# A change to a kernel

A Trainium2 kernel in raw Bass. Each change is traced through the code before it is run; then its result is given, and at the end why.

## The inputs

The reference program's inputs, by name, type and shape:

~~~text
r_feat_index: int32 [512, 39]
L0_rec_feat_value: float32 [512, 39]
L0_rec_emb_table: float32 [125000, 16]
L0_rec_linear_w: float32 [624, 1]
L0_rec_linear_b: float32 [1]
L0_rec_conv_w1: float32 [128, 39, 39]
L0_rec_conv_b1: float32 [128]
L0_rec_conv_w2: float32 [128, 64, 39]
L0_rec_conv_b2: float32 [128]
L0_rec_deep_w1: float32 [624, 400]
L0_rec_deep_b1: float32 [400]
L0_rec_bn_g1: float32 [400]
L0_rec_bn_b1: float32 [400]
L0_rec_deep_w2: float32 [400, 400]
L0_rec_deep_b2: float32 [400]
L0_rec_bn_g2: float32 [400]
L0_rec_bn_b2: float32 [400]
L0_rec_out_w: float32 [593, 1]
L0_rec_out_b: float32 [1]
~~~

## The kernel

This version passes the check below.

~~~python
import concourse.bass as bass
from concourse import mybir
from contextlib import ExitStack
BATCH, FIELDS, DIM, VOCAB = 512, 39, 16, 125000
H1, H2 = 128, 128
NEXT = H1 // 2
HIDDEN = 400
BN_EPS = 1e-5
ROWS = 64
BLOCKS = BATCH // ROWS
TOK = DIM * ROWS
BANK = 512
CHUNKS = TOK // BANK
HALF_F = (FIELDS + 1) // 2
FLAT_FIELDS = [7, 7, 6]
FLAT_ROWS = [DIM * n for n in FLAT_FIELDS]
FLAT_TILES = [(q, half, DIM * min(n, FIELDS - HALF_F * half - 7 * q))
              for half in range(2) for q, n in enumerate(FLAT_FIELDS)]
OFFSETS = [[3 * t + 1, 3 * t + 2, 3 * t + 3] for t in range(6)] + [[0, 19]]
L1_TILES = len(OFFSETS)
L2_PAIRS = FIELDS // 2
TAIL = L2_PAIRS
L2_TILES = L2_PAIRS + 1
HID_K = 100
HID_T = HIDDEN // HID_K
HIGH_AT = 64
STACK = HIGH_AT + FIELDS
STEADY_X = [0, 2, 7, 9, 12, 14, 17]
X_AT = {0: [4, 6, 8, 10, 15, 17, 19], 1: [0, 3, 9, 11, 13, 15, 17], BLOCKS - 2: [0, 2, 4, 6, 8, 10, 12], BLOCKS - 1: []}
P_AT = {0: [(21, 18), (24, TAIL)], BLOCKS - 3: [], BLOCKS - 2: [],
        BLOCKS - 1: [(1, TAIL), (3, 18), (5, 17), (7, 16), (9, 15), (11, 14), (13, 13), (15, 12)]}
STEADY_P = [(20, 18), (23, TAIL)]
T_AT = {0: 13, 1: 7}
STEADY_T = 5
DVE_LOW = {-1: [], 0: [24], BLOCKS - 3: [26], BLOCKS - 2: [26], BLOCKS - 1: [1]}
POOL_LOW = {-1: [], 0: [], BLOCKS - 3: [1, 3, 5, 8, 10, 12, 15, 17, 20, 22, 24],
            BLOCKS - 2: [1, 3, 5, 7, 9, 11, 13, 15, 17, 19, 21, 23, 25], BLOCKS - 1: [0, 2, 4, 6, 8, 10, 12, 14, 16]}
STEADY_DVE_LOW = [23]
STEADY_POOL_LOW = [1, 4, 6, 10, 13, 16, 19, 22]
def order_of(j):
    if j < 0:
        return [('x', 0, t) for t in range(L1_TILES)]
    xs, ps = X_AT.get(j, STEADY_X), dict(P_AT.get(j, STEADY_P))
    loaded = iter([t for t in range(L2_TILES) if t not in ps.values()])
    tiles = []
    for n in range((L1_TILES if j < BLOCKS - 1 else 0) + L2_TILES):
        if n in xs:
            tiles.append(('x', j + 1, xs.index(n)))
        elif n in ps:
            tiles.append(('p', j, ps[n]))
        else:
            tiles.append(('d', j, next(loaded)))
    return tiles
SEQ, AT, WHERE = [], {}, []
for _j in range(-1, BLOCKS):
    for _n, _tile in enumerate(order_of(_j)):
        AT[_j, _n] = len(SEQ)
        SEQ.append(_tile)
        WHERE.append((_j, _n))
INDEX = {tile: s for s, tile in enumerate(SEQ)}
LAST_X = [INDEX['x', j, L1_TILES - 1] for j in range(BLOCKS)]
FIRST_X = [INDEX['x', j, 0] for j in range(BLOCKS)]
L2_OF = [[s for s, tile in enumerate(SEQ) if tile[0] in 'pd' and tile[1] == j] for j in range(BLOCKS)]
RING, PLACED_RING, HIGH_RING, LOW_RING = 9, 3, 6, 5
DVE_SPLITS = [s for s, (j, n) in enumerate(WHERE) if n in DVE_LOW.get(j, STEADY_DVE_LOW)]
POOL_SPLITS = [s for s, (j, n) in enumerate(WHERE) if n in POOL_LOW.get(j, STEADY_POOL_LOW)]
SPLITS = sorted(DVE_SPLITS + POOL_SPLITS)
LOADED = [s for s, tile in enumerate(SEQ) if tile[0] == 'd']
PLACED = [s for s, tile in enumerate(SEQ) if tile[0] in 'xp']
COPIED = [s for s, tile in enumerate(SEQ) if tile[0] == 'p']
PUT2_FROM = 2 * min(t for kind, _, t in SEQ if kind == 'p')
assert all(s in DVE_SPLITS for s, tile in enumerate(SEQ) if tile[2] == TAIL)
assert not set(DVE_SPLITS) & set(POOL_SPLITS)
def rows_of(s):
    kind, _, t = SEQ[s]
    return FIELDS * len(OFFSETS[t]) if kind == 'x' else 128
def is_tail(s):
    return SEQ[s][0] != 'x' and SEQ[s][2] == TAIL
def build(nc, idx, emb, lin_w, lin_b, w1a, w1b, b1, w2, b2, dw1, db1, g1, be1, dw2, db2, g2, be2,
          ow_lin, ow_hi, ow_h2, ow_y, ob, out):
    F32, F32R, I32 = mybir.dt.float32, mybir.dt.float32r, mybir.dt.int32
    ALU, ACT, AX = mybir.AluOpType, mybir.ActivationFunctionType, mybir.AxisListType
    xs = nc.dram_tensor("xs_scratch", [BLOCKS * FIELDS, TOK], F32).ap()
    def xs_rows(row, n, row_stride):
        return bass.AP(xs.tensor, row * TOK, [[row_stride * TOK, n], [1, TOK]])
    ctx = ExitStack()
    with ctx:
        def sb(name, shape, dt=F32):
            return ctx.enter_context(nc.sbuf_tensor(name, shape, dt))
        def ps(name, shape, dt=F32):
            return ctx.enter_context(nc.psum_tensor(name, shape, dt))
        def sem(name):
            return ctx.enter_context(nc.semaphore(name))
        idx_raw = sb("idx_raw", [128, BLOCKS, HALF_F], I32)
        idx_wrap = sb("idx_wrap", [128, BLOCKS, HALF_F], F32)
        idx_all = sb("idx_all", [128, BLOCKS, HALF_F], I32)
        G = sb("G", [128, 2, HALF_F * DIM])
        ident = sb("ident", [128, 128])
        flatT = sb("flatT", [FLAT_ROWS[0], len(FLAT_FIELDS), 2, BATCH])
        xT = sb("xT", [FLAT_ROWS[0], len(FLAT_FIELDS), 2, ROWS])
        ring = sb("ring", [128, RING, TOK])
        placed = sb("placed", [128, PLACED_RING, TOK])
        zh = sb("zh", [128, HIGH_RING, TOK], F32R)
        zl = sb("zl", [128, LOW_RING, TOK], F32R)
        xa = sb("xa", [3 * FIELDS, 2, TOK])
        x2 = sb("x2", [STACK, TOK])
        stack = sb("stack", [STACK, 3, TOK], F32R)
        w1b_sb = ring[0:3 * FIELDS, 0, 0:L1_TILES * H1].rearrange("p (t o) -> p t o", t=L1_TILES)
        eye2 = sb("eye2", [STACK, 2 * FIELDS], F32R)
        put1 = sb("put1", [STACK, L1_TILES, 128], F32R)
        put2 = sb("put2", [STACK, 2 * L2_TILES - PUT2_FROM, NEXT], F32R)
        hi = sb("hi", [128, TOK])
        h2s = sb("h2s", [128, TOK])
        hi_sum = sb("hi_sum", [128, BATCH])
        h2_sum = sb("h2_sum", [128, BATCH])
        w2s = sb("w2s", [128, L2_TILES, H2])
        w1s = sb("w1s", [3 * FIELDS, L1_TILES, H1])
        w1h = sb("w1h", [3 * FIELDS, L1_TILES, H1], F32R)
        w1l = sb("w1l", [3 * FIELDS, L1_TILES, H1], F32R)
        w2h = sb("w2h", [128, L2_TILES, H2], F32R)
        w2l = sb("w2l", [128, L2_TILES, H2], F32R)
        b1_sb = sb("b1_sb", [H1, 1])
        b1_dup = sb("b1_dup", [128, 1])
        b2_sb = sb("b2_sb", [H2, 1])
        dw1_sb = sb("dw1_sb", [FLAT_ROWS[0], len(FLAT_TILES), HIDDEN + 1])
        vec = sb("vec", [HID_K, 6, HID_T])
        lb_sb = sb("lb_sb", [HID_K + 1, 1])
        def pre(t):
            return (x2[0:HID_K, :] if t < 2 else xa[0:HID_K, (BLOCKS - 2) % 2, :])[:, BATCH * (t % 2):BATCH * (t % 2 + 1)]
        flat_room = flatT[:, :, :, :].rearrange("p q h b -> p (q h b)")
        act = flat_room[0:HID_K + 1, 0:HID_T * BATCH].rearrange("p (t b) -> p t b", t=HID_T)
        dw2_rooms = [xa[0:HID_K, (BLOCKS - 1) % 2, 0:2 * HIDDEN].rearrange("p (t o) -> p t o", t=2),
                     flat_room[0:HID_K, HID_T * BATCH:HID_T * BATCH + 2 * HIDDEN].rearrange("p (t o) -> p t o", t=2)]
        stats = sb("stats", [HID_K, HID_T, 6])
        mv = sb("mv", [HID_K, HID_T, 2])
        bn = sb("bn", [HID_K, 8, HID_T])
        scale = sb("scale", [HID_K, 2, HID_T])
        shift = sb("shift", [HID_K, 2, HID_T])
        ow_hi_sb = sb("ow_hi_sb", [128, 1])
        ow_h2_sb = sb("ow_h2_sb", [H2, 1])
        ow_y_sb = sb("ow_y_sb", [HID_K + 1, HID_T])
        ob_sb = sb("ob_sb", [1, 1])
        res = sb("res", [1, BATCH])
        p_n = [ps("p_n0", [128, TOK]), ps("p_n1", [128, TOK])]
        p_h2 = ps("p_h2", [H2, TOK])
        p_x = ps("p_x", [128, TOK])
        s_idx = sem("s_idx")
        s_clamp = sem("s_clamp")
        s_w = sem("s_w")
        s_small = sem("s_small")
        s_ident = sem("s_ident")
        s_gather = [sem("s_gather0"), sem("s_gather1")]
        s_zero = sem("s_zero")
        s_sym = sem("s_sym")
        s_eye = sem("s_eye")
        s_put = sem("s_put")
        s_wh = sem("s_wh")
        s_wl = sem("s_wl")
        s_tp = sem("s_tp")
        s_x = sem("s_x")
        s_te = sem("s_te")
        s_xs = sem("s_xs")
        s_x2 = sem("s_x2")
        s_xa = sem("s_xa")
        s_high_x = sem("s_high_x")
        s_low_x = sem("s_low_x")
        s_load = [sem(f"s_load{r}") for r in range(RING)]
        s_place = sem("s_place")
        s_copy = sem("s_copy")
        s_z = sem("s_z")
        s_zh = sem("s_zh")
        s_low_dve = sem("s_low_dve")
        s_low_pool = sem("s_low_pool")
        s_mm = sem("s_mm")
        s_n = sem("s_n")
        s_hi = sem("s_hi")
        s_dup = sem("s_dup")
        s_hi_sum = sem("s_hi_sum")
        s_h2 = sem("s_h2")
        s_h2_sum = sem("s_h2_sum")
        s_deep = sem("s_deep")
        s_pre = sem("s_pre")
        s_bn = sem("s_bn")
        s_eps = sem("s_eps")
        s_root = sem("s_root")
        s_coef = sem("s_coef")
        s_act = sem("s_act")
        s_lin = sem("s_lin")
        s_dw2 = sem("s_dw2")
        s_acc = sem("s_acc")
        s_res = sem("s_res")
        s_out = sem("s_out")
        s_past = sem("s_past")
        def own_wait(eng, semaphore, value):
            eng.wait_ge(semaphore, value)
            eng.sem_inc(s_past, 1)
        def z_of(s):
            if SEQ[s][0] == 'd':
                return ring[0:rows_of(s), LOADED.index(s) % RING, :]
            return placed[0:rows_of(s), PLACED.index(s) % PLACED_RING, :]
        def high_of(s):
            return zh[0:rows_of(s), SPLITS.index(s) % HIGH_RING, :]
        def low_of(s):
            return zl[0:rows_of(s), SPLITS.index(s) % LOW_RING, :]
        def wait_low_room(eng, s):
            if SPLITS.index(s) >= LOW_RING:
                own_wait(eng, s_mm, SPLITS[SPLITS.index(s) - LOW_RING] + 1)
        def room_of_t(b):
            return p_n[1] if b == 1 else p_x
        def wait_used(eng, s):
            if s in DVE_SPLITS:
                own_wait(eng, s_low_dve, DVE_SPLITS.index(s) + 1)
            elif s in POOL_SPLITS:
                own_wait(eng, s_low_pool, POOL_SPLITS.index(s) + 1)
            else:
                own_wait(eng, s_mm, s + 1)
        block = ctx.enter_context(nc.Block())
        weight_parts = [(w1h[:, 0:6, :], w1l[:, 0:6, :], w1s[:, 0:6, :]),
                        (w1h[0:78, 6, :], w1l[0:78, 6, :], w1s[0:78, 6, :]),
                        (w2h[:, :, :], w2l[:, :, :], w2s[:, :, :])]
        XS_PARTS = [(0, None, 7), (1, None, 7), (2, 0, 6), (2, 1, 5)]
        XS_LANDED = 16 * len(XS_PARTS)
        XA_LANDED, X2_LANDED = 16 * 3, 16 * 2
        SMALL = 16 * (4 + 2 * len(FLAT_TILES) + 6 + 6)
        LOW_BEHIND, COPY_AHEAD = 2, 3
        S5, S6, S7 = BLOCKS - 3, BLOCKS - 2, BLOCKS - 1
        T_PE, T_ACT = {1: (-1, 3)}, {1: (-1, 3)}
        for b in range(2, BLOCKS):
            t_at = T_AT.get(b - 2, STEADY_T)
            T_PE[b], T_ACT[b] = (b - 2, t_at - 4), (b - 2, t_at)
        XA_ACT = {b: (at[0], at[1] + 5) for b, at in T_ACT.items()}
        HIGH_X_ACT = {b: (at[0], at[1] + 13) for b, at in T_ACT.items()}
        LOW_X_POOL = {b: (at[0], at[1] + 14) for b, at in T_ACT.items()}
        XA_ACT[1], HIGH_X_ACT[1] = (-1, 3), (-1, 6)
        LOW_X_DVE = (0, 0)
        HI_ACT, DUP_ACT, N_ACT = {}, {}, {}
        for b in range(1, BLOCKS):
            j, n = WHERE[LAST_X[b]]
            HI_ACT[b], DUP_ACT[b], N_ACT[b] = (j, n + 3), (j, n + 4), (j, n + 5)
        H2_ACT = {b: (b + 1, 2) for b in range(BLOCKS - 1)}
        HI_SUM = {b: (at[0], at[1] + 2) for b, at in N_ACT.items()}
        HI_SUM[0] = (0, 3)
        H2_SUM = {b: (b + 1, 5) for b in range(BLOCKS - 1)}
        DEEP1_AT = [(S5, 13), (S5, 17), (S6, 13), (S6, 17)]
        BIAS1_AT = [(S5, 20), (S5, 24), (S6, 20), (S6, 23)]
        STAT1_AT = [(S5, 22), (S5, 26), (S6, 22), (S6, 25)]
        EPS1_AT, ROOT1_AT, COEF1_AT, ACT1_AT = (S6, 25), (S6, 24), (S6, 26), (S6, 26)
        DEEP2_AT = [(S7, 1), (S7, 3), (S7, 5), (S7, 7)]
        BIAS2_AT = [(S7, 5), (S7, 7), (S7, 9), (S7, 11)]
        STAT2_AT = [(S7, 6), (S7, 8), (S7, 10), (S7, 12)]
        EPS2_AT, ROOT2_AT, COEF2_AT, ACT2_AT = (S7, 12), (S7, 12), (S7, 13), (S7, 14)
        DW2_AT = [(S6, 14), (S6, 23)]
        TOTAL_AT = (S7, 15)
        GATHERS = {}
        for b in range(3, BLOCKS):
            for f in range(HALF_F):
                GATHERS.setdefault((b - 3, 2 + 23 * f // HALF_F), []).append((b, f))
        def works_at(s, *works):
            return [work for (j, n), work in works if AT[j, 0] + n == s]
        def each(table, work):
            return [(at, lambda b=b: work(b)) for b, at in (table.items() if isinstance(table, dict) else enumerate(table))]
        def scratch_write(eng, b, parts):
            for q, half, fields in parts:
                halves = 2 if half is None else 1
                half = half or 0
                row = b * FIELDS + 7 * q + HALF_F * half
                dst = bass.AP(xs.tensor, row * TOK, [[ROWS, DIM * fields], [HALF_F * TOK, halves], [1, ROWS]])
                eng.dma_start(dst, xT[0:DIM * fields, q, half:half + halves, :]).then_inc(s_xs, 16)
        def load_x(eng, b):
            for at in (0, HIGH_AT):
                eng.dma_start(x2[at:at + FIELDS, :], xs_rows(b * FIELDS, FIELDS, 1)).then_inc(s_x2, 16)
            for g in range(3):
                eng.dma_start(xa[FIELDS * g:FIELDS * (g + 1), b % 2, :], xs_rows(b * FIELDS, FIELDS, 1)).then_inc(s_xa, 16)
        @block.sync
        def _(sp):
            sp.dma_start(idx_raw[:, :, :], idx).then_inc(s_idx, 16)
            sp.dma_start(w1s[:, 0:6, :], w1a[:, 0:6, :]).then_inc(s_w, 16)
            sp.dma_start(w1s[0:78, 6, :], w1a[0:78, 6, :]).then_inc(s_w, 16)
            sp.dma_start(w1b_sb[:, 0:6, :], w1b[:, 0:6, :]).then_inc(s_w, 16)
            sp.dma_start(w1b_sb[FIELDS:2 * FIELDS, 6, :], w1b[FIELDS:2 * FIELDS, 6, :]).then_inc(s_w, 16)
            sp.dma_start(w2s[:, 0:L2_PAIRS, :], w2[0:128 * L2_PAIRS, :].rearrange("(t p) o -> p t o", p=128)).then_inc(s_w, 16)
            for half in range(2):
                sp.dma_start(w2s[NEXT * half:NEXT * (half + 1), TAIL, :], w2[128 * L2_PAIRS:, :]).then_inc(s_w, 16)
            sp.dma_start(b1_sb[:, :], b1).then_inc(s_small, 16)
            for half in range(2):
                sp.dma_start(b1_dup[NEXT * half:NEXT * (half + 1), :], b1[0:NEXT, :]).then_inc(s_small, 16)
            sp.dma_start(b2_sb[:, :], b2).then_inc(s_small, 16)
            row = 0
            for n, (_, _, r) in enumerate(FLAT_TILES):
                sp.dma_start(dw1_sb[0:r, n, 0:HIDDEN], dw1[row:row + r, :]).then_inc(s_small, 16)
                sp.dma_start(dw1_sb[0:r, n, HIDDEN:], lin_w[row:row + r, :]).then_inc(s_small, 16)
                row += r
            for n, v in enumerate((db1, g1, be1, db2, g2, be2)):
                sp.dma_start(vec[:, n, :], v).then_inc(s_small, 16)
            sp.wait_ge(s_zero, 4)
            for dst, src in ((lb_sb[HID_K:, :], lin_b), (ow_y_sb[HID_K:, HID_T - 1:], ow_lin),
                             (ow_y_sb[0:HID_K, :], ow_y), (ow_h2_sb[:, :], ow_h2), (ob_sb[:, :], ob)):
                sp.dma_start(dst, src).then_inc(s_small, 16)
            sp.dma_start(ow_hi_sb[NEXT:128, :], ow_hi).then_inc(s_small, 16)
            own_wait(sp, s_x, len(FLAT_ROWS))
            scratch_write(sp, 0, XS_PARTS[2:])
            own_wait(sp, s_xs, XS_LANDED)
            load_x(sp, 0)
            for m, s in enumerate(LOADED):
                _, j, t = SEQ[s]
                if s == L2_OF[j][0] or LOADED[m - 1] < L2_OF[j][0]:
                    own_wait(sp, s_xs, XS_LANDED * (j + 1))
                if m == 0:
                    own_wait(sp, s_sym, 2)
                if m >= RING:
                    wait_used(sp, LOADED[m - RING])
                for half in range(2):
                    sp.dma_start(ring[NEXT * half:NEXT * (half + 1), m % RING, :],
                                 xs_rows(j * FIELDS + min(2 * t + half, FIELDS - 1), NEXT, 0)).then_inc(s_load[m % RING], 16)
            sp.wait_ge(s_res, 1)
            sp.dma_start(out.rearrange("b o -> o b"), res[:, :]).then_inc(s_out, 16)
            sp.wait_ge(s_out, 16)
        @block.gpsimd
        def _(pool):
            def gather(b, f):
                nc.gpsimd.indirect_dma_start(
                    G[:, b % 2, DIM * f:DIM * (f + 1)], None, emb[:, :],
                    bass.IndirectOffsetOnAxis(idx_all[:, b, f:f + 1], 0)).then_inc(s_gather[b % 2], 16)
            def low_x(b):
                own_wait(pool, s_high_x, b + 1)
                nc.gpsimd.tensor_tensor(stack[0:FIELDS, b % 3, :], x2[0:FIELDS, :], stack[0:FIELDS, b % 3, :].bitcast(F32),
                                        ALU.subtract).then_inc(s_low_x, 1)
            def low_part(s):
                wait_low_room(pool, s)
                own_wait(pool, s_zh, SPLITS.index(s) + 1)
                nc.gpsimd.tensor_tensor(low_of(s), z_of(s), high_of(s).bitcast(F32), ALU.subtract).then_inc(s_low_pool, 1)
            nc.gpsimd.memset(ident[:, :], 0.0).then_inc(s_ident, 1)
            pool.wait_ge(s_ident, 1)
            nc.gpsimd.affine_select(out=ident[:, :], in_=ident[:, :], compare_op=ALU.not_equal, fill=1.0,
                                    base=0, pattern=[[-1, 128]], channel_multiplier=1).then_inc(s_ident, 1)
            pool.wait_ge(s_clamp, 3)
            for b in range(2):
                for f in range(HALF_F):
                    gather(b, f)
            own_wait(pool, s_tp, 1)
            for f in range(HALF_F):
                gather(2, f)
            works = each({b: at for b, at in LOW_X_POOL.items() if b > 1}, low_x)
            for s, (j, n) in enumerate(WHERE):
                if s in POOL_SPLITS:
                    low_part(s)
                for b, f in GATHERS.get((j, n), []):
                    if f == 0:
                        own_wait(pool, s_tp, b - 1)
                    gather(b, f)
                for work in works_at(s, *works):
                    work()
        @block.vector
        def _(dve):
            dve.wait_ge(s_idx, 16)
            nc.vector.tensor_scalar(idx_wrap[:, :, :], idx_raw[:, :, :], 0.0, float(VOCAB), ALU.is_lt, ALU.mult).then_inc(s_clamp, 1)
            dve.wait_ge(s_clamp, 1)
            nc.vector.tensor_tensor(idx_wrap[:, :, :], idx_wrap[:, :, :], idx_raw[:, :, :], ALU.add).then_inc(s_clamp, 1)
            dve.wait_ge(s_clamp, 2)
            nc.vector.tensor_scalar(idx_all[:, :, :], idx_wrap[:, :, :], 0.0, float(VOCAB - 1), ALU.max, ALU.min).then_inc(s_clamp, 1)
            nc.vector.memset(w1b_sb[0:FIELDS, 6, :], 0.0).then_inc(s_zero, 1)
            nc.vector.memset(lb_sb[96:, :], 0.0).then_inc(s_zero, 1)
            nc.vector.memset(x2[:, :], 0.0).then_inc(s_zero, 1)
            nc.vector.memset(put1[:, :, :].bitcast(F32), 0.0).then_inc(s_zero, 1)
            dve.wait_ge(s_zero, 4)
            dve.wait_ge(s_ident, 2)
            for copy in range(2):
                nc.vector.tensor_copy(eye2[0:HIGH_AT, FIELDS * copy:FIELDS * (copy + 1)], ident[0:HIGH_AT, 0:FIELDS]).then_inc(s_eye, 1)
                nc.vector.tensor_copy(eye2[HIGH_AT:, FIELDS * copy:FIELDS * (copy + 1)], ident[HIGH_AT:STACK, HIGH_AT:STACK]).then_inc(s_eye, 1)
            dve.wait_ge(s_eye, 4)
            one = eye2[:, :].bitcast(F32)
            for t, offs in enumerate(OFFSETS):
                for g, off in enumerate(offs):
                    nc.vector.tensor_copy(put1[:, t, FIELDS * g:FIELDS * (g + 1)], one[:, off:off + FIELDS]).then_inc(s_put, 1)
            for f in range(PUT2_FROM, 2 * L2_TILES):
                nc.vector.tensor_copy(put2[:, f - PUT2_FROM, :], one[:, min(f, FIELDS - 1):min(f, FIELDS - 1) + 1].to_broadcast([STACK, NEXT])).then_inc(s_put, 1)
            dve.wait_ge(s_w, 7 * 16)
            nc.vector.tensor_tensor(w1s[:, 0:6, :], w1s[:, 0:6, :], w1b_sb[:, 0:6, :], ALU.add).then_inc(s_sym, 1)
            nc.vector.tensor_tensor(w1s[0:78, 6, :], w1s[0:78, 6, :], w1b_sb[0:78, 6, :], ALU.add).then_inc(s_sym, 1)
            dve.wait_ge(s_wh, 1)
            dve.wait_ge(s_sym, 2)
            for high, low, whole in weight_parts:
                last = nc.vector.tensor_tensor(low, whole, high.bitcast(F32), ALU.subtract)
            last.then_inc(s_wl, 1)
            def low_part(s):
                if is_tail(s):
                    dve.wait_ge(s_zh, SPLITS.index(s) + 1)
                    nc.vector.tensor_tensor(high_of(s)[NEXT:128, :], z_of(s)[NEXT:128, :], high_of(s)[NEXT:128, :].bitcast(F32),
                                            ALU.subtract).then_inc(s_low_dve, 1)
                else:
                    wait_low_room(dve, s)
                    dve.wait_ge(s_zh, SPLITS.index(s) + 1)
                    nc.vector.tensor_tensor(low_of(s), z_of(s), high_of(s).bitcast(F32), ALU.subtract).then_inc(s_low_dve, 1)
            def low_x(b):
                dve.wait_ge(s_high_x, b + 1)
                nc.vector.tensor_tensor(stack[0:FIELDS, b, :], x2[0:FIELDS, :], stack[0:FIELDS, b, :].bitcast(F32),
                                        ALU.subtract).then_inc(s_low_x, 1)
            def product(s):
                kind, b, t = SEQ[s]
                r = rows_of(s)
                if kind == 'd':
                    m = LOADED.index(s)
                    dve.wait_ge(s_load[m % RING], 32 * (m // RING + 1))
                    x = z_of(s)
                elif kind == 'p':
                    dve.wait_ge(s_copy, COPIED.index(s) + 1)
                    x = z_of(s)
                else:
                    a = PLACED.index(s)
                    if a >= PLACED_RING:
                        wait_used(dve, PLACED[a - PLACED_RING])
                    dve.wait_ge(s_place, a + 1)
                    x = (p_h2 if s < L1_TILES and a % 2 else p_x)[0:r, :]
                if kind == 'x':
                    dve.wait_ge(s_xa, XA_LANDED * (b + 1))
                    by = xa[0:r, b % 2, :]
                else:
                    dve.wait_ge(s_n, b + 1)
                    by = p_n[b % 2][:, :]
                nc.vector.tensor_tensor(z_of(s), by, x, ALU.mult).then_inc(s_z, 1)
            def sum_d(dst, src, b):
                return nc.vector.tensor_reduce(dst[:, ROWS * b:ROWS * (b + 1)],
                                               src.rearrange("p (d b) -> p b d", d=DIM), AX.X, ALU.add)
            def sum_h2(b):
                dve.wait_ge(s_h2, b + 1)
                sum_d(h2_sum[:, :], h2s[:, :], b).then_inc(s_h2_sum, 1)
            def sum_hi(b):
                dve.wait_ge(s_hi, b + 1)
                sum_d(hi_sum[NEXT:128, :], hi[NEXT:128, :], b).then_inc(s_hi_sum, 1)
            count = [0]
            def chain(ins):
                count[0] += 1
                ins.then_inc(s_bn, 1)
                dve.wait_ge(s_bn, count[0])
            def statistics(layer, t):
                dve.wait_ge(s_pre, layer * HID_T + t + 1)
                chain(nc.vector.bn_stats(stats[:, t, :], pre(t)))
                chain(nc.vector.bn_aggr(mv[:, t, :], stats[:, t, :]))
            def add_eps(layer):
                nc.vector.tensor_scalar(bn[:, 0, :], mv[:, :, 1], BN_EPS, None, ALU.add).then_inc(s_eps, 1)
            def coefficients(layer):
                dve.wait_ge(s_root, layer + 1)
                chain(nc.vector.reciprocal(bn[:, 2, :], bn[:, 1, :]))
                chain(nc.vector.tensor_tensor(bn[:, 3, :], bn[:, 0, :], bn[:, 2, :], ALU.mult))
                chain(nc.vector.tensor_tensor(bn[:, 4, :], bn[:, 3, :], bn[:, 1, :], ALU.add))
                chain(nc.vector.tensor_scalar(bn[:, 5, :], bn[:, 4, :], 0.5, None, ALU.mult))
                chain(nc.vector.reciprocal(bn[:, 6, :], bn[:, 5, :]))
                chain(nc.vector.tensor_tensor(scale[:, layer, :], bn[:, 6, :], vec[:, 3 * layer + 1, :], ALU.mult))
                chain(nc.vector.tensor_tensor(bn[:, 7, :], mv[:, :, 0], scale[:, layer, :], ALU.mult))
                nc.vector.tensor_tensor(shift[:, layer, :], vec[:, 3 * layer + 2, :], bn[:, 7, :], ALU.subtract).then_inc(s_coef, 1)
            works = [(LOW_X_DVE, lambda: low_x(1))] + each(HI_SUM, sum_hi) + each(H2_SUM, sum_h2)
            works += each(STAT1_AT, lambda t: statistics(0, t)) + each(STAT2_AT, lambda t: statistics(1, t))
            works += [(EPS1_AT, lambda: add_eps(0)), (COEF1_AT, lambda: (dve.wait_ge(s_small, SMALL), coefficients(0)))]
            works += [(EPS2_AT, lambda: add_eps(1)), (COEF2_AT, lambda: coefficients(1))]
            low_x(0)
            for s in range(len(SEQ)):
                product(s)
                if s - LOW_BEHIND in DVE_SPLITS:
                    low_part(s - LOW_BEHIND)
                for work in works_at(s, *works):
                    work()
            for s in range(len(SEQ) - LOW_BEHIND, len(SEQ)):
                if s in DVE_SPLITS:
                    low_part(s)
            sum_h2(BLOCKS - 1)
        @block.tensor
        def _(pe):
            def transposes(b):
                own_wait(pe, s_gather[b % 2], 16 * HALF_F * (b // 2 + 1))
                if b >= 2:
                    room_in_p_x(('t', b))
                for q, r in enumerate(FLAT_ROWS):
                    last = nc.tensor.transpose(room_of_t(b)[0:r, 128 * q:128 * (q + 1)],
                                               G[:, b % 2, FLAT_ROWS[0] * q:FLAT_ROWS[0] * q + r], ident[:, :])
                last.then_inc(s_tp, 1)
            user = [('t', 0)]
            def room_in_p_x(by):
                what, n = user[0]
                if what == 't':
                    pe.wait_ge(s_te, n + 1)
                elif what == 'tile' and n in COPIED:
                    pe.wait_ge(s_copy, COPIED.index(n) + 1)
                elif what == 'tile':
                    pe.wait_ge(s_z, n + 1)
                else:
                    pe.wait_ge(s_pre, n + 1)
                    if n == HID_T - 1:
                        pe.wait_ge(s_lin, 1)
                user[0] = by
            def place(s):
                kind, b, t = SEQ[s]
                a = PLACED.index(s)
                if kind == 'x' and t == 0:
                    pe.wait_ge(s_low_x, b + 1)
                acc = p_x
                if s < L1_TILES and a % 2:
                    acc = p_h2
                    if a >= 2:
                        pe.wait_ge(s_z, s - 1)
                elif s < L1_TILES and a:
                    pe.wait_ge(s_z, s - 1)
                    user[0] = ('tile', s)
                else:
                    room_in_p_x(('tile', s))
                put = put1[:, t, :] if kind == 'x' else put2[:, 2 * t - PUT2_FROM:2 * t - PUT2_FROM + 2, :].rearrange("p f c -> p (f c)")
                for c in range(CHUNKS):
                    last = nc.tensor.matmul(acc[:, BANK * c:BANK * (c + 1)], put, stack[:, b % 3, BANK * c:BANK * (c + 1)],
                                            start=True, stop=True)
                last.then_inc(s_place, 1)
            def contract(s):
                kind, b, t = SEQ[s]
                layer = 1 if kind == 'x' else 2
                r = rows_of(s)
                if layer == 1:
                    acc, first, final = p_n[b % 2], s == FIRST_X[b], s == LAST_X[b]
                    if first and b == 1:
                        pe.wait_ge(s_te, 2)
                    if first and b >= 2:
                        pe.wait_ge(s_z, L2_OF[b - 2][-1] + 1)
                else:
                    acc, first, final = p_h2, s == L2_OF[b][0], s == L2_OF[b][-1]
                    if first and b:
                        pe.wait_ge(s_h2, b)
                def mm(c, w, x, start=False, stop=False):
                    return nc.tensor.matmul(acc[:, BANK * c:BANK * (c + 1)], w, x[:, BANK * c:BANK * (c + 1)],
                                            start=start, stop=stop)
                if s not in SPLITS:
                    pe.wait_ge(s_z, s + 1)
                    w = (w1s if layer == 1 else w2s)[0:r, t, :]
                    for c in range(CHUNKS):
                        last = mm(c, w, z_of(s), first, final)
                else:
                    wh, wl = ((w1h, w1l) if layer == 1 else (w2h, w2l))
                    wh, wl = wh[0:r, t, :], wl[0:r, t, :]
                    high, low = high_of(s), low_of(s)
                    rest, count = (s_low_dve, DVE_SPLITS) if s in DVE_SPLITS else (s_low_pool, POOL_SPLITS)
                    if is_tail(s):
                        pe.wait_ge(rest, count.index(s) + 1)
                        for c in range(CHUNKS):
                            mm(c, wl, high, first)
                        for c in range(CHUNKS):
                            last = mm(c, wh, high, False, final)
                    else:
                        pe.wait_ge(s_zh, SPLITS.index(s) + 1)
                        for c in range(CHUNKS):
                            mm(c, wl, high, first)
                        for c in range(CHUNKS):
                            mm(c, wh, high)
                        pe.wait_ge(rest, count.index(s) + 1)
                        for c in range(CHUNKS):
                            last = mm(c, wh, low, False, final)
                last.then_inc(s_mm, 1)
            def deep(layer, t):
                n = layer * HID_T + t
                p_d = (p_x if layer == 0 else p_n[0])[:, BANK * (t % 2):BANK * (t % 2 + 1)]
                if n == 0:
                    pe.wait_ge(s_te, BLOCKS)
                    pe.wait_ge(s_small, SMALL)
                if layer == 0:
                    room_in_p_x(('deep', n))
                else:
                    pe.wait_ge(s_act, HID_T)
                    pe.wait_ge(s_lin, 1)
                    if t == 0:
                        pe.wait_ge(s_dw2, 32)
                        pe.wait_ge(s_z, L2_OF[BLOCKS - 2][-1] + 1)
                    if t >= 2:
                        pe.wait_ge(s_pre, n - 1)
                if layer == 0:
                    parts = [(dw1_sb[0:r, c, :], flatT[0:r, q, half, :]) for c, (q, half, r) in enumerate(FLAT_TILES)]
                else:
                    parts = [(dw2_rooms[c // 2][:, c % 2, :], act[0:HID_K, c, :]) for c in range(HID_T)]
                end = HIDDEN + 1 if n == HID_T - 1 else HID_K * (t + 1)
                for c, (w, x) in enumerate(parts):
                    last = nc.tensor.matmul(p_d[0:end - HID_K * t, :], w[:, HID_K * t:end], x,
                                            start=c == 0, stop=c == len(parts) - 1)
                last.then_inc(s_deep, 1)
            total = p_n[0][0:1, 0:BANK]
            def total_begin():
                pe.wait_ge(s_hi_sum, BLOCKS)
                pe.wait_ge(s_pre, 2 * HID_T)
                nc.tensor.matmul(total, ow_hi_sb[NEXT:128, :], hi_sum[NEXT:128, :], start=True, stop=False)
                pe.wait_ge(s_act, 2 * HID_T)
                for t in range(HID_T):
                    r = HID_K if t < HID_T - 1 else HID_K + 1
                    nc.tensor.matmul(total, ow_y_sb[0:r, t:t + 1], act[0:r, t, :], start=False, stop=False)
            pe.wait_ge(s_ident, 2)
            transposes(0)
            pe.wait_ge(s_put, sum(map(len, OFFSETS)) + 2 * L2_TILES - PUT2_FROM)
            for s in range(3):
                place(s)
            pe.wait_ge(s_wl, 1)
            place_after = {}
            free_at, transposed = 0, set()
            for s in PLACED[3:]:
                for b, (j, n) in T_PE.items():
                    if b > 1 and b not in transposed and AT[T_ACT[b]] < s:
                        transposed.add(b)
                        free_at = max(free_at, AT[j, 0] + n + 2)
                at = s - 3 if s < L1_TILES or s == FIRST_X[1] else max(free_at, s - 6, L1_TILES - 1)
                assert at <= s - 3
                place_after.setdefault(at, []).append(s)
                free_at = max(at, s - 5 if s in COPIED else s - 2)
            works = each(T_PE, transposes)
            works += each(DEEP1_AT, lambda t: deep(0, t)) + each(DEEP2_AT, lambda t: deep(1, t))
            works += [(TOTAL_AT, total_begin)]
            for s in range(len(SEQ)):
                contract(s)
                for work in works_at(s, *works):
                    work()
                for a in sorted(place_after.get(s, [])):
                    place(a)
            pe.wait_ge(s_h2_sum, BLOCKS)
            nc.tensor.matmul(total, ow_h2_sb[:, :], h2_sum[:, :], start=False, stop=True).then_inc(s_acc, 1)
        @block.scalar
        def _(sc):
            sc.wait_ge(s_sym, 2)
            for high, _, whole in weight_parts:
                last = nc.scalar.activation(high, whole, ACT.Copy)
            last.then_inc(s_wh, 1)
            def out_of_transposes(b):
                sc.wait_ge(s_tp, b + 1)
                for q, r in enumerate(FLAT_ROWS):
                    nc.scalar.activation(xT[0:r, q, :, :].rearrange("p a b -> p (a b)"), room_of_t(b)[0:r, 128 * q:128 * (q + 1)],
                                         ACT.Copy).then_inc(s_x, 1)
                for q, r in enumerate(FLAT_ROWS):
                    last = nc.scalar.activation(flatT[0:r, q, :, ROWS * b:ROWS * (b + 1)],
                                                room_of_t(b)[0:r, 128 * q:128 * (q + 1)].rearrange("p (a b) -> p a b", a=2), ACT.Copy)
                last.then_inc(s_te, 1)
                own_wait(sc, s_x, len(FLAT_ROWS) * (b + 1))
                scratch_write(nc.scalar, b, XS_PARTS if b else XS_PARTS[:2])
            def load_fields(b):
                own_wait(sc, s_xs, XS_LANDED * (b + 1))
                own_wait(sc, s_low_x, b)
                if b >= 2:
                    own_wait(sc, s_z, LAST_X[b - 2] + 1)
                load_x(nc.scalar, b)
            def load_dw2(part):
                if part == 0:
                    own_wait(sc, s_z, LAST_X[BLOCKS - 1] + 1)
                else:
                    own_wait(sc, s_deep, HID_T)
                nc.scalar.dma_start(dw2_rooms[part], dw2[2 * HID_K * part:2 * HID_K * (part + 1), :].rearrange(
                    "(t p) o -> p t o", p=HID_K)).then_inc(s_dw2, 16)
            def high_x(b):
                sc.wait_ge(s_x2, X2_LANDED * (b + 1))
                if b >= 3:
                    placed_by = [a for a, s in enumerate(PLACED) if SEQ[s][1] == b - 3][-1]
                    sc.wait_ge(s_place, placed_by + 1)
                nc.scalar.activation(stack[:, b % 3, :], x2[:, :], ACT.Copy).then_inc(s_high_x, 1)
            def high_part(s):
                q = SPLITS.index(s)
                sc.wait_ge(s_z, s + 1)
                if q >= HIGH_RING:
                    sc.wait_ge(s_mm, SPLITS[q - HIGH_RING] + 1)
                nc.scalar.activation(high_of(s), z_of(s), ACT.Copy).then_inc(s_zh, 1)
            def hi_out_of_l1(b):
                sc.wait_ge(s_mm, LAST_X[b] + 1)
                if b:
                    sc.wait_ge(s_hi_sum, b)
                nc.scalar.activation(hi[NEXT:128, :], p_n[b % 2][NEXT:128, :], ACT.Relu, bias=b1_sb[NEXT:128, :]).then_inc(s_hi, 1)
            def copy_fields(s):
                a = PLACED.index(s)
                if a >= PLACED_RING:
                    wait_used(sc, PLACED[a - PLACED_RING])
                sc.wait_ge(s_place, a + 1)
                nc.scalar.activation(z_of(s), p_x[:, :], ACT.Copy).then_inc(s_copy, 1)
            def second_n(b):
                sc.wait_ge(s_hi, b + 1)
                nc.scalar.activation(p_n[b % 2][NEXT:128, :], p_n[b % 2][0:NEXT, :], ACT.Relu,
                                     bias=b1_dup[NEXT:128, :]).then_inc(s_dup, 1)
            def first_n(b):
                sc.wait_ge(s_dup, b + 1)
                nc.scalar.activation(p_n[b % 2][0:NEXT, :], p_n[b % 2][0:NEXT, :], ACT.Relu,
                                     bias=b1_dup[0:NEXT, :]).then_inc(s_n, 1)
            def out_of_l2(b):
                sc.wait_ge(s_mm, L2_OF[b][-1] + 1)
                if b:
                    sc.wait_ge(s_h2_sum, b)
                nc.scalar.activation(h2s[:, :], p_h2[:, :], ACT.Relu, bias=b2_sb[:, :]).then_inc(s_h2, 1)
            def deep_bias(layer, t):
                n = layer * HID_T + t
                p_d = (p_x if layer == 0 else p_n[0])[:, BANK * (t % 2):BANK * (t % 2 + 1)]
                sc.wait_ge(s_deep, n + 1)
                if layer:
                    sc.wait_ge(s_act, HID_T)
                elif t < 2:
                    sc.wait_ge(s_low_x, BLOCKS)
                else:
                    sc.wait_ge(s_z, LAST_X[BLOCKS - 2] + 1)
                nc.scalar.activation(pre(t), p_d[0:HID_K, :], ACT.Identity, bias=vec[:, 3 * layer, t:t + 1]).then_inc(s_pre, 1)
                if n == HID_T - 1:
                    nc.scalar.activation(act[96:HID_K + 1, t, :], p_d[96:HID_K + 1, :], ACT.Identity,
                                         bias=lb_sb[96:, :]).then_inc(s_lin, 1)
            def deep_root(layer):
                sc.wait_ge(s_eps, layer + 1)
                nc.scalar.activation(bn[:, 1, :], bn[:, 0, :], ACT.Sqrt).then_inc(s_root, 1)
            def deep_act(layer):
                sc.wait_ge(s_coef, layer + 1)
                if layer:
                    sc.wait_ge(s_deep, 2 * HID_T)
                else:
                    sc.wait_ge(s_lin, 1)
                for t in range(HID_T):
                    nc.scalar.activation(act[0:HID_K, t, :], pre(t), ACT.Relu, bias=shift[:, layer, t:t + 1],
                                         scale=scale[:, layer, t:t + 1]).then_inc(s_act, 1)
            out_of_transposes(0)
            high_x(0)
            works = [((-1, 6), lambda: (sc.wait_ge(s_small, SMALL), hi_out_of_l1(0), second_n(0), first_n(0)))]
            works += each(T_ACT, out_of_transposes) + each(XA_ACT, load_fields) + each(HIGH_X_ACT, high_x)
            works += each(HI_ACT, hi_out_of_l1) + each(DUP_ACT, second_n) + each(N_ACT, first_n) + each(H2_ACT, out_of_l2)
            works += each(BIAS1_AT, lambda t: deep_bias(0, t)) + each(BIAS2_AT, lambda t: deep_bias(1, t))
            works += each(DW2_AT, load_dw2) + [(ROOT1_AT, lambda: deep_root(0)), (ACT1_AT, lambda: deep_act(0))]
            works += [(ROOT2_AT, lambda: deep_root(1)), (ACT2_AT, lambda: deep_act(1))]
            for s in range(len(SEQ)):
                if s in SPLITS:
                    high_part(s)
                for work in works_at(s, *works):
                    work()
                if s + COPY_AHEAD in COPIED:
                    copy_fields(s + COPY_AHEAD)
            out_of_l2(BLOCKS - 1)
            sc.wait_ge(s_acc, 1)
            nc.scalar.activation(res[:, :], p_n[0][0:1, 0:BANK], ACT.Identity, bias=ob_sb[:, :]).then_inc(s_res, 1)
def kernel(**inputs):
    import numpy as _np
    import concourse.bacc as _bacc
    from concourse import mybir as _mybir
    from concourse.bass_utils import run_bass_kernel_spmd as _run
    a = {k.replace("L0_rec_", ""): _np.asarray(v) for k, v in inputs.items()}
    w1 = a["conv_w1"]
    i = _np.arange(FIELDS)
    order = [k for tile in OFFSETS for k in tile]
    fwd = _np.concatenate([w1[:, i, (i + k) % FIELDS].T for k in order] + [w1[:, i, i].T])
    bwd = _np.concatenate([w1[:, (i + k) % FIELDS, i].T for k in order] + [w1[:, i, i].T])
    fields = _np.minimum(_np.arange(2 * HALF_F), FIELDS - 1).reshape(2, HALF_F)
    idx = a["r_feat_index"].reshape(BLOCKS, ROWS, FIELDS)[:, :, fields].transpose(2, 1, 0, 3).reshape(128, BLOCKS, HALF_F)
    def tiles(w):
        return w.reshape(L1_TILES, 3 * FIELDS, H1).transpose(1, 0, 2)
    def hidden(v):
        return v.reshape(HID_T, HID_K).T
    ow = a["out_w"]
    cuts = [0, 1, 1 + NEXT, 1 + NEXT + H2, 1 + NEXT + H2 + HIDDEN]
    ow_lin, ow_hi, ow_h2, ow_y = (ow[cuts[n]:cuts[n + 1]] for n in range(4))
    sent = {
        "idx": idx, "emb": a["emb_table"],
        "lin_w": a["linear_w"], "lin_b": a["linear_b"].reshape(1, 1),
        "w1a": tiles(fwd), "w1b": tiles(bwd), "b1": a["conv_b1"].reshape(H1, 1),
        "w2": a["conv_w2"].transpose(2, 1, 0).reshape(FIELDS * NEXT, H2), "b2": a["conv_b2"].reshape(H2, 1),
        "dw1": a["deep_w1"], "db1": hidden(a["deep_b1"]), "g1": hidden(a["bn_g1"]), "be1": hidden(a["bn_b1"]),
        "dw2": a["deep_w2"], "db2": hidden(a["deep_b2"]), "g2": hidden(a["bn_g2"]), "be2": hidden(a["bn_b2"]),
        "ow_lin": ow_lin, "ow_hi": ow_hi, "ow_h2": ow_h2, "ow_y": hidden(ow_y), "ob": a["out_b"].reshape(1, 1),
    }
    nc = _bacc.Bacc("TRN2", target_bir_lowering=False, num_devices=1)
    arrays, args = {}, []
    for name, v in sent.items():
        v = _np.ascontiguousarray(v)
        arrays[f"in_{name}"] = v
        args.append(nc.dram_tensor(f"in_{name}", v.shape, _mybir.dt.from_np(v.dtype), kind="ExternalInput").ap())
    out = nc.dram_tensor("out_y", (BATCH, 1), _mybir.dt.float32, kind="ExternalOutput").ap()
    build(nc, *args, out)
    r = _run(nc, [arrays], core_ids=[0])
    return r.results[0]["out_y"]
~~~

## The check

Each version is built for the chip and then run in the instruction-level simulator with its race detector on. The run must end, and the outputs must be finite and agree with the reference within bounds. A version can fail by a data race, a semaphore race, a deadlock, NaN or inf, wrong values, a read of memory that it has not written, or a refusal by the build. The simulator fills memory that was never written with NaN and refuses most reads of bytes that still belong to an earlier tile.

## Change 1, to the kernel above

~~~diff
--- before.py
+++ after.py
@@ -26,22 +26,21 @@
 HIGH_AT = 64
 STACK = HIGH_AT + FIELDS
 STEADY_X = [0, 2, 7, 9, 12, 14, 17]
-X_AT = {0: [4, 6, 8, 10, 15, 17, 19], 1: [0, 3, 9, 11, 13, 15, 17], BLOCKS - 2: [0, 2, 4, 6, 8, 10, 12], BLOCKS - 1: []}
-P_AT = {0: [(21, 18), (24, TAIL)], BLOCKS - 3: [], BLOCKS - 2: [],
-        BLOCKS - 1: [(1, TAIL), (3, 18), (5, 17), (7, 16), (9, 15), (11, 14), (13, 13), (15, 12)]}
+X_AT = {0: [4, 6, 8, 10, 15, 17, 19], 1: [4, 6, 9, 11, 13, 15, 17], BLOCKS - 2: [2, 4, 6, 8, 10, 12, 14], BLOCKS - 1: []}
+P_AT = {0: [(21, 18), (24, TAIL)], BLOCKS - 3: [], BLOCKS - 2: [], BLOCKS - 1: []}
 STEADY_P = [(20, 18), (23, TAIL)]
-T_AT = {0: 13, 1: 7}
-STEADY_T = 5
-DVE_LOW = {-1: [], 0: [24], BLOCKS - 3: [26], BLOCKS - 2: [26], BLOCKS - 1: [1]}
-POOL_LOW = {-1: [], 0: [], BLOCKS - 3: [1, 3, 5, 8, 10, 12, 15, 17, 20, 22, 24],
-            BLOCKS - 2: [1, 3, 5, 7, 9, 11, 13, 15, 17, 19, 21, 23, 25], BLOCKS - 1: [0, 2, 4, 6, 8, 10, 12, 14, 16]}
-STEADY_DVE_LOW = [23]
+T_AT = {0: 13}
+STEADY_T = 7
+DVE_LOW = {-1: [], 0: [2, 9, 13, 18, 24, 26], BLOCKS - 3: [1, 6, 11, 16], BLOCKS - 2: [0, 5, 16, 20], BLOCKS - 1: [0, 4, 8, 12, 16]}
+POOL_LOW = {-1: [], 0: [], BLOCKS - 3: [3, 5, 8, 10, 13, 15, 18, 20, 22, 24],
+            BLOCKS - 2: [1, 3, 7, 9, 11, 13, 15, 17, 19, 21, 23, 25], BLOCKS - 1: [1, 3, 5, 7, 9, 11, 13, 15]}
+STEADY_DVE_LOW = [3, 8, 15, 23, 25]
 STEADY_POOL_LOW = [1, 4, 6, 10, 13, 16, 19, 22]
 def order_of(j):
     if j < 0:
         return [('x', 0, t) for t in range(L1_TILES)]
     xs, ps = X_AT.get(j, STEADY_X), dict(P_AT.get(j, STEADY_P))
-    loaded = iter([t for t in range(L2_TILES) if t not in ps.values()])
+    loaded = iter([t for t in [TAIL, *range(L2_PAIRS)] if t not in ps.values()])
     tiles = []
     for n in range((L1_TILES if j < BLOCKS - 1 else 0) + L2_TILES):
         if n in xs:
@@ -61,13 +60,13 @@
 LAST_X = [INDEX['x', j, L1_TILES - 1] for j in range(BLOCKS)]
 FIRST_X = [INDEX['x', j, 0] for j in range(BLOCKS)]
 L2_OF = [[s for s, tile in enumerate(SEQ) if tile[0] in 'pd' and tile[1] == j] for j in range(BLOCKS)]
-RING, PLACED_RING, HIGH_RING, LOW_RING = 9, 3, 6, 5
+RING, PLACED_RING, HIGH_RING, LOW_RING = 9, 5, 5, 4
 DVE_SPLITS = [s for s, (j, n) in enumerate(WHERE) if n in DVE_LOW.get(j, STEADY_DVE_LOW)]
 POOL_SPLITS = [s for s, (j, n) in enumerate(WHERE) if n in POOL_LOW.get(j, STEADY_POOL_LOW)]
 SPLITS = sorted(DVE_SPLITS + POOL_SPLITS)
 LOADED = [s for s, tile in enumerate(SEQ) if tile[0] == 'd']
 PLACED = [s for s, tile in enumerate(SEQ) if tile[0] in 'xp']
-COPIED = [s for s, tile in enumerate(SEQ) if tile[0] == 'p']
+COPIED = [s for s in PLACED if s >= L1_TILES]
 PUT2_FROM = 2 * min(t for kind, _, t in SEQ if kind == 'p')
 assert all(s in DVE_SPLITS for s, tile in enumerate(SEQ) if tile[2] == TAIL)
 assert not set(DVE_SPLITS) & set(POOL_SPLITS)
@@ -222,16 +221,16 @@
         XS_LANDED = 16 * len(XS_PARTS)
         XA_LANDED, X2_LANDED = 16 * 3, 16 * 2
         SMALL = 16 * (4 + 2 * len(FLAT_TILES) + 6 + 6)
-        LOW_BEHIND, COPY_AHEAD = 2, 3
+        LOW_BEHIND, COPY_AHEAD, PLACE_AHEAD = 4, 2, 7
         S5, S6, S7 = BLOCKS - 3, BLOCKS - 2, BLOCKS - 1
-        T_PE, T_ACT = {1: (-1, 3)}, {1: (-1, 3)}
+        T_PE, T_ACT = {1: (-1, 5)}, {1: (-1, 5)}
         for b in range(2, BLOCKS):
             t_at = T_AT.get(b - 2, STEADY_T)
-            T_PE[b], T_ACT[b] = (b - 2, t_at - 4), (b - 2, t_at)
+            T_PE[b], T_ACT[b] = (b - 2, t_at - 5), (b - 2, t_at)
         XA_ACT = {b: (at[0], at[1] + 5) for b, at in T_ACT.items()}
-        HIGH_X_ACT = {b: (at[0], at[1] + 13) for b, at in T_ACT.items()}
-        LOW_X_POOL = {b: (at[0], at[1] + 14) for b, at in T_ACT.items()}
-        XA_ACT[1], HIGH_X_ACT[1] = (-1, 3), (-1, 6)
+        HIGH_X_ACT = {b: (at[0], at[1] + 12) for b, at in T_ACT.items()}
+        LOW_X_POOL = {b: (at[0], at[1] + 13) for b, at in T_ACT.items()}
+        XA_ACT[1], HIGH_X_ACT[1] = (-1, 5), (-1, 6)
         LOW_X_DVE = (0, 0)
         HI_ACT, DUP_ACT, N_ACT = {}, {}, {}
         for b in range(1, BLOCKS):
@@ -241,9 +240,9 @@
         HI_SUM = {b: (at[0], at[1] + 2) for b, at in N_ACT.items()}
         HI_SUM[0] = (0, 3)
         H2_SUM = {b: (b + 1, 5) for b in range(BLOCKS - 1)}
-        DEEP1_AT = [(S5, 13), (S5, 17), (S6, 13), (S6, 17)]
-        BIAS1_AT = [(S5, 20), (S5, 24), (S6, 20), (S6, 23)]
-        STAT1_AT = [(S5, 22), (S5, 26), (S6, 22), (S6, 25)]
+        DEEP1_AT = [(S5, 12), (S5, 15), (S6, 13), (S6, 16)]
+        BIAS1_AT = [(S5, 20), (S5, 23), (S6, 21), (S6, 24)]
+        STAT1_AT = [(S5, 22), (S5, 25), (S6, 23), (S6, 25)]
         EPS1_AT, ROOT1_AT, COEF1_AT, ACT1_AT = (S6, 25), (S6, 24), (S6, 26), (S6, 26)
         DEEP2_AT = [(S7, 1), (S7, 3), (S7, 5), (S7, 7)]
         BIAS2_AT = [(S7, 5), (S7, 7), (S7, 9), (S7, 11)]
@@ -402,7 +401,7 @@
                     m = LOADED.index(s)
                     dve.wait_ge(s_load[m % RING], 32 * (m // RING + 1))
                     x = z_of(s)
-                elif kind == 'p':
+                elif s in COPIED:
                     dve.wait_ge(s_copy, COPIED.index(s) + 1)
                     x = z_of(s)
                 else:
@@ -410,7 +409,7 @@
                     if a >= PLACED_RING:
                         wait_used(dve, PLACED[a - PLACED_RING])
                     dve.wait_ge(s_place, a + 1)
-                    x = (p_h2 if s < L1_TILES and a % 2 else p_x)[0:r, :]
+                    x = (p_h2 if a % 2 else p_x)[0:r, :]
                 if kind == 'x':
                     dve.wait_ge(s_xa, XA_LANDED * (b + 1))
                     by = xa[0:r, b % 2, :]
@@ -590,17 +589,10 @@
             for s in range(3):
                 place(s)
             pe.wait_ge(s_wl, 1)
-            place_after = {}
-            free_at, transposed = 0, set()
+            place_after, after = {}, 0
             for s in PLACED[3:]:
-                for b, (j, n) in T_PE.items():
-                    if b > 1 and b not in transposed and AT[T_ACT[b]] < s:
-                        transposed.add(b)
-                        free_at = max(free_at, AT[j, 0] + n + 2)
-                at = s - 3 if s < L1_TILES or s == FIRST_X[1] else max(free_at, s - 6, L1_TILES - 1)
-                assert at <= s - 3
-                place_after.setdefault(at, []).append(s)
-                free_at = max(at, s - 5 if s in COPIED else s - 2)
+                after = max(after, s - (3 if s < L1_TILES or s == FIRST_X[1] else PLACE_AHEAD))
+                place_after.setdefault(after, []).append(s)
             works = each(T_PE, transposes)
             works += each(DEEP1_AT, lambda t: deep(0, t)) + each(DEEP2_AT, lambda t: deep(1, t))
             works += [(TOTAL_AT, total_begin)]
@@ -664,7 +656,7 @@
                 if a >= PLACED_RING:
                     wait_used(sc, PLACED[a - PLACED_RING])
                 sc.wait_ge(s_place, a + 1)
-                nc.scalar.activation(z_of(s), p_x[:, :], ACT.Copy).then_inc(s_copy, 1)
+                nc.scalar.activation(z_of(s), p_x[0:rows_of(s), :], ACT.Copy).then_inc(s_copy, 1)
             def second_n(b):
                 sc.wait_ge(s_hi, b + 1)
                 nc.scalar.activation(p_n[b % 2][NEXT:128, :], p_n[b % 2][0:NEXT, :], ACT.Relu,
~~~

### Trace

1. The diff, in order.
- `X_AT`, `P_AT`, `T_AT`/`STEADY_T`: new order of tiles; no `p` tiles in blocks 5, 6, 7; `T_AT` loses block 1.
- `DVE_LOW`, `POOL_LOW`, `STEADY_DVE_LOW`: more DVE splits, touching `zh`, `zl`, `s_low_dve`, `s_low_pool`.
- `loaded`: TAIL is loaded first when it is not placed.
- Rings: `placed` 3 to 5, `zh` 6 to 5, `zl` 5 to 4.
- `COPIED`: now every placed tile with s >= 7, so x tiles of blocks 1 to 7 go through ACT and `s_copy`.
- `LOW_BEHIND` 4, `COPY_AHEAD` 2, `PLACE_AHEAD` 7; `T_PE`, `T_ACT`, `HIGH_X_ACT`, `LOW_X_POOL` are shifted.
- `DEEP1_AT`, `BIAS1_AT`, `STAT1_AT` are shifted; `p_x`, `s_deep`, `s_pre`.
- DVE `product`: the branch is by `COPIED`, and `x` is chosen by `a % 2`.
- PE place planning: `free_at` and `transposed` go, a plain maximum replaces them.
- `copy_fields`: copies only `rows_of(s)` rows.

2. Asserts and space. Block -1 has 7 tiles, blocks 0 to 6 have 27, so AT[j,0] = 7 + 27j. TAIL falls at (0,24), (1..4,23), (5,1), (6,0), (7,0); each n is in that block's `DVE_LOW`. The DVE and Pool lists are disjoint in every block. Rings: +2 placed, -1 `zh`, -1 `zl` slots of 4 KiB is zero growth. `PUT2_FROM` becomes 36, so `put2` shrinks to 4 entries; its fill loop, the `s_put` count and the index `2 * t - PUT2_FROM` for t = 18, 19 (0 and 2) agree. Closed.

3. Does a TAIL of kind 'd' have all rows written? SP loads `min(2 * t + half, FIELDS - 1)` into both halves: field 38 twice, 128 rows. ACT writes all of `high_of(s)`, DVE overwrites rows 64 to 127 after `s_zh`. Closed.

4. First trips. Tiles 0 to 6 alternate `p_x` and `p_h2`, and a = s there, so dropping `s < L1_TILES` from the choice changes nothing. FIRST_X[1] = (0,4), s = 11, is placed after contract 8; (0,6) and (0,8) also land at 8. Place (0,6) needs `s_copy` for (0,4), which ACT performs at (0,2); that needs product (0,2) and `wait_used(sc, PLACED[2])`, i.e. `s_mm` 3. Place (0,8) needs the copy of (0,6) at ACT (0,4), with nothing else due on ACT in between. `copy_fields` writes the rows that DVE then reads, after `s_place`. Closed.

5. A middle trip: can transposes and copies block each other? For b >= 3 `T_PE` is (b-2,2) and `T_ACT` is (b-2,7). ACT before its work at 7 has copied tiles up to n = 8; those were placed at n - 7 <= 1, ahead of the transposes. Tile 9 is placed at 2 after the transposes (works run before places), and its copy comes at ACT step 7 after `out_of_transposes`. For b = 2: PE 8, ACT 13; tile 15 is placed at 8 after the transposes, tile 10 at 3. Closed with no slack.

6. Low and high rooms with `LOW_BEHIND` 4. A placed tile u needs contract u - 7, hence low parts up to u - 7, which DVE runs by product u - 3. High room: six consecutive splits span at least 5 positions, while ACT at s' - 2 is at most s - 4 when PE has finished s - 7; the slot's former tile is at most s - 9. Closed.

7. Is the stack ready for FIRST_X? FIRST_X[2] = (1,4) is placed after contract (0,24); `low_x(2)` is Pool's work at (0,26), with no Pool splits in block 0, and `high_x(2)` is ACT's at (0,25). Contract (0,24) needs the DVE low part after product (1,1), which needs `s_n` 2 from ACT (0,24). For b = 3 to 6 the place is at (b-2,20) and Pool's `low_x` at (b-2,20); the low part of 19 precedes it. No cycle.

8. `out_of_l2` at (b+1,2) waits for contract (b,26). In block 1, place of tile 6 is after (0,26), and needs the copy of tile 4 at ACT step 2, behind `out_of_l2`; contract (0,26) is already issued. Closed.

9. Now `DEEP1_AT = [(S5, 12), (S5, 15), ...]` with S5 = 5. Block 5 takes `STEADY_X` (the `X_AT` keys are 0, 1, 6, 7), so LAST_X[6] is (5,17). AT[5,0] = 142: (5,12) = 154, (5,15) = 157, (5,17) = 159, (5,20) = 162.
Tile (5,17) is placed after (5,10). `deep(0,0)` at 154 calls `room_in_p_x(('deep', 0))`, waits for the copy of (5,17) at ACT (5,15), and that is reachable: the high part of 15 needs contract (5,6), long done. It then leaves `user[0] = ('deep', 0)`.

10. `deep(0,1)` at 157 runs after contract 157 and before contract 158. The next place is FIRST_X[7] = (6,2) at (5,22), and no transposes remain, so `user[0]` is still ('deep', 0). The branch `pe.wait_ge(s_pre, n + 1)` therefore waits for `s_pre` >= 1. The wait ignores that the two deep tiles use different halves of `p_x`.

11. Who raises `s_pre` to 1? `deep_bias(0, 0)` on ACT, `BIAS1_AT[0]` = (5,20), s = 162. What precedes it there? `HI_ACT[b] = (j, n + 3)` with b = 6 gives (5,20), the same step. In the `works` list `each(HI_ACT, hi_out_of_l1)` stands before `each(BIAS1_AT, ...)`, and `works_at` keeps list order. `hi_out_of_l1(6)` begins `sc.wait_ge(s_mm, LAST_X[b] + 1)`, i.e. `s_mm` >= 160.

12. `s_mm` is raised once per contract, by PE alone. PE stopped after contract 157, so `s_mm` is 158. Contracts 158 and 159 come after `deep(0,1)` in PE's own stream. Could PE's wait be met in another way? Only ACT's `deep_bias` activations increment `s_pre`, and the other ones come later in ACT's stream. Could ACT pass `hi_out_of_l1(6)`? No. The Trainium skill's architecture page says that each engine has its own instruction stream and that engines meet only through semaphores, so nothing lifts either wait. In the old table `deep(0,1)` sat at (5,17), after contract 159 had been issued, so the same ACT wait could be met.

13. Remaining places, briefly. Block 6: `deep(0,3)` at (6,16) waits for `s_pre` 3 at ACT (6,21), while HI_ACT[7] = (6,17) needs contract (6,14), already issued. Layer 2 positions are unaltered.

14. Weighing. No unordered access turned up in the rings, `p_x` or the stack before block 5. The cycle of steps 10 to 12 is fixed by program order: PE waits for `s_pre` 1 before contract (5,17), ACT waits for that contract before the bias that raises `s_pre`. It is met on every schedule, long before any output. The forecast is a deadlock.

Verdict before the run: it deadlocks (chance of passing: 3 in 100).

### Result

The version deadlocked.

~~~text
DeadlockException: Deadlock detected!
simulate(): machine quiescent with 42 timeline(s) still parked — deadlock:
  core 0 I-1424: parked on SemWait { wait: SyncWait { sync_type: semaphore, id: 133, ant_name: Some("s_zh"), wait_mode: sem_ge_imm, wait_value: Some(71), wait_reg: None }, receive_overhead_ns: 8 }
  core 0 I-2208: parked on SemWait { wait: SyncWait { sync_type: semaphore, id: 144, ant_name: Some("s_pre"), wait_mode: sem_ge_imm, wait_value: Some(1), wait_reg: None }, receive_overhead_ns: 7 }
  core 0 I-3523: parked on SemWait { wait: SyncWait { sync_type: semaphore, id: 144, ant_name: Some("s_pre"), wait_mode: sem_ge_imm, wait_value: Some(1), wait_reg: None }, receive_overhead_ns: 29 }
[cut]
~~~

## Trying a fix

Steps 10 to 12 found it: the two `s_pre` waits for 1 fit `deep(0,1)` and `statistics(0,0)`; `s_zh` 71 is Pool awaiting split (5,22). With its wait for `s_pre` 1 kept and `HI_ACT` before `BIAS1_AT`, `deep(0,1)` must follow contract 159. Moving `BIAS1_AT[0]` earlier fails: it needs `low_x(7)`, itself behind Pool's split (5,20).

~~~diff
--- before.py
+++ after.py
@@ -241,5 +241,5 @@
         HI_SUM[0] = (0, 3)
         H2_SUM = {b: (b + 1, 5) for b in range(BLOCKS - 1)}
-        DEEP1_AT = [(S5, 12), (S5, 15), (S6, 13), (S6, 16)]
+        DEEP1_AT = [(S5, 12), (S5, 17), (S6, 13), (S6, 16)]
         BIAS1_AT = [(S5, 20), (S5, 23), (S6, 21), (S6, 24)]
         STAT1_AT = [(S5, 22), (S5, 25), (S6, 23), (S6, 25)]
~~~

At (5,17) contract 159 is issued, so `hi_out_of_l1(6)` and then the first bias can finish. The new risk is the place of (6,2) after (5,22), which now waits for `s_pre` 2 from ACT (5,23); that step needs no later contract. `deep(0,3)`, the copies of block 6 and the rooms of block 7 also trace through. No buffer or count changes; an unseen race in the late blocks remains possible. Chance of passing: 90 in 100.

The patched version passed the check.

The pass confirms that (5,17) lets PE and ACT past this point, and that the later waits on `s_pre` are met; the patched version was not run on a chip. The wait of the place of (6,2) for `s_pre` 2 is not new with the patch: change 1 has the same wait, and its run stopped before it. It cures the fault and gives up only the earlier place of `deep(0,1)`, keeping the rest of the change. In the code, listing `BIAS1_AT` before `HI_ACT` in ACT's `works` would also break this cycle; no run tested that.

## Why change 1 failed

The rule comes from the code: each engine runs its stream in order, so a wait must not need an increment that stands, on the other engine, behind a wait for the first engine's own later work. Before the change, `DEEP1_AT[1]` at (5,17) protected these lines: works run after the contract of their step, so LAST_X[6] was contracted first. A chip would hang too, by the same waits; not run.

The trace in hindsight. Steps 9 to 12 decided it: the positions 154, 157, 159 and 162, the order of `HI_ACT` before `BIAS1_AT`, and `s_mm` 158 against 160 all recount. That the failing run reached block 5 speaks for steps 4 to 8 against a deadlock in the earlier blocks. Step 13's wait of `deep(0, 3)` for `s_pre` 3 was not reached by the failing run; the patched version kept it and ran to the end, which bears that step out.

To carry over. When a PE work is moved earlier in a position table, check each wait it makes against the other engine's stream: whatever stands before the awaited increment there must not need a PE instruction that now comes after the moved work.
